# A change to a kernel

A Trainium2 kernel in raw Bass. Each change is traced through the code before it is run; then its result is given, and at the end why.

## The inputs

From the reference program:

~~~python
kernel_name = 'mk_hybrid_d2_jaxref_r4_5d9b63'
~~~

The reference program's inputs, by name, type and shape:

~~~text
L0_attn_a_x: float32 [8, 512, 256]
L0_attn_a_W_q: float32 [256, 256]
L0_attn_a_W_k: float32 [256, 256]
L0_attn_a_W_v: float32 [256, 256]
L0_attn_a_W_o: float32 [256, 256]
L0_attn_a_W_down_kv: float32 [256, 64]
L0_attn_a_W_up_k: float32 [64, 256]
L0_attn_a_W_up_v: float32 [64, 256]
L0_attn_b_Wqkv: float32 [256, 768]
L0_attn_b_Wo: float32 [256, 256]
L0_ffn_Wg: float32 [256, 256]
L0_ffn_bg: float32 [256]
L0_ffn_We: float32 [8, 256, 256]
L0_ffn_be: float32 [8, 256]
L1_attn_a_qkv_w: float32 [768, 256]
L1_attn_a_out_w: float32 [256, 256]
L1_attn_a_out_b: float32 [256]
L1_attn_b_w_dk: float32 [256, 128]
L1_attn_b_b_dk: float32 [128]
L1_attn_b_w_dv: float32 [256, 128]
L1_attn_b_b_dv: float32 [128]
L1_attn_b_w_uk: float32 [128, 256]
L1_attn_b_b_uk: float32 [256]
L1_attn_b_w_uv: float32 [128, 256]
L1_attn_b_b_uv: float32 [256]
L1_attn_b_w_o: float32 [256, 256]
L1_attn_b_b_o: float32 [256]
L1_ffn_Wr: float32 [256, 8]
L1_ffn_W1: float32 [8, 256, 1024]
L1_ffn_W2: float32 [8, 1024, 256]
~~~

## The kernel

This version passes the check below. Parts that the changes do not touch are left out, as marked.

~~~python
from contextlib import ExitStack
import numpy as np
import concourse.bass as bass
from concourse import mybir
F32, BF16 = mybir.dt.float32, mybir.dt.bfloat16
I32, U32 = mybir.dt.int32, mybir.dt.uint32
ALU, ACT, AX = mybir.AluOpType, mybir.ActivationFunctionType, mybir.AxisListType
P = 128
NB, S, D = 8, 512, 256
H, HD = 16, 16
E = 8
F = 1024
T = NB * S
NT = T // P
EPS = 1e-5
def apart(eng, value, held):
    if isinstance(value, int):
        return value
    value = eng.to_reg(value)
    eng.wait_ge(held, 16)
    return value
HALF_TILES = NT // 2
CAP = T // E
HALF_SLOTS = T // 2 + E * P
EXPERT_TILES = HALF_SLOTS // P
CAP_SLOTS = E * CAP
ROW_W, STATS, RSTD_COL, GATE, TOKEN, TOKEN_LAST = D + 8, slice(D, D + 2), D + 2, D + 4, D + 5, D + 6
NO_TOKEN = 1 << 20
# ... lines 29 to 38 stand in the diff
def routed_small(nc, g, ins, results):
    X, MV, RSTD, XN, slot, weight = (g[n] for n in ("X", "MV", "RSTD", "XN", "slot", "weight"))
    ident, con, xe, ye = g["ident"], g["con"], g["xe"], g["ye"]
    RING, NQ = 8, NT // 4
    with ExitStack() as ctx:
        def sb(name, shape, dt):
            return ctx.enter_context(nc.sbuf_tensor(f"{g['layer']}_{name}", shape, dt))
        def sem(name):
            return nc.alloc_semaphore(f"{g['layer']}_{name}")
        psT = ctx.enter_context(nc.psum_tensor(f"{g['layer']}_turned", [P, 2, S], F32))
        psL = ctx.enter_context(nc.psum_tensor(f"{g['layer']}_logits_results", [P, 4, S], F32))
        psR = ctx.enter_context(nc.psum_tensor(f"{g['layer']}_ranks", [P, HALF_TILES, E], F32))
        psC = ctx.enter_context(nc.psum_tensor(f"{g['layer']}_totals", [P, HALF_TILES, E], F32))
        wg, bg = sb("wg", [P, 2, D], F32), sb("bg", [P, D], F32)
        we, be = sb("we", [P, 2, E * D], F32), sb("be", [P, E * D], F32)
        nmr = sb("nmr", [P, NT], F32)
        xnT, lg = sb("xnT", [P, 2, 2, S], F32), sb("lg", [P, 4, 2, D], F32)
        top, idx = sb("top", [P, 4, 8], F32), sb("idx", [P, 4, 8], U32)
        ntop, sums = sb("ntop", [P, NT], F32), sb("sums", [P, NT], F32)
        first, low3 = sb("first", [P, NT], U32), sb("low3", [P, HALF_TILES], U32)
        ex = sb("ex", [P, 2, D], F32)
        best, rank = sb("best", [P, HALF_TILES], F32), sb("rank", [P, HALF_TILES], F32)
        ohb = sb("ohb", [P, HALF_TILES, E], BF16)
        tot, inc = sb("tot", [P, E, HALF_TILES], F32), sb("inc", [P, E, HALF_TILES], F32)
        rk = sb("rk", [P, HALF_TILES, E], F32)
        cnt_i, blk, blk_inc = sb("cnt_i", [P, E], I32), sb("blk", [P, E], F32), sb("blk_inc", [P, E], F32)
        past, tef = sb("past", [P, EXPERT_TILES, E], F32), sb("tef", [P, EXPERT_TILES], F32)
        te = [sb(f"te{h}", [P, EXPERT_TILES], I32) for h in range(2)]
        xin, xT = sb("xin", [P, RING, D], F32), sb("xT", [P, 2, 2, P], F32)
        y, st = sb("y", [P, RING, D], F32), sb("st", [P, 4, 6], F32)
        gate_loaded, loaded = sem("gate_in"), sem("weights_in")
        root, rstd_done, xn_ready = sem("root"), sem("rstd_done"), sem("xn_ready")
        n_ready, n_taken = sem("normal_turned"), sem("normal_taken")
        l_ready, l_taken = sem("logits_ready"), sem("logits_taken")
        top_done, first_done, exp_done = sem("top_done"), sem("first_done"), sem("exp_done")
        steps, oh_ready, counted = sem("steps"), sem("one_hot_ready"), sem("counted")
        slots_ready, te_ready = sem("slots_ready"), sem("tile_experts_ready")
        scattered = [sem(f"dispatched{h}") for h in range(2)]
        x_loaded = [sem(f"x_loaded{i}") for i in range(RING)]
        y_stored = [sem(f"y_stored{i}") for i in range(RING)]
        t_ready, t_taken, y_ready, y_taken = sem("t_ready"), sem("t_taken"), sem("y_ready"), sem("y_taken")
        block = ctx.enter_context(nc.Block())
        TILES = 2 * EXPERT_TILES
        def place(n):
            return n // EXPERT_TILES, slice(n % EXPERT_TILES * P, n % EXPERT_TILES * P + P)
        def tile_experts(engine, ring):
            half, at = divmod(ring * RING, EXPERT_TILES)
            _, values = nc.values_load_multi_w_load_instructions(te[half][0:1, at:at + RING], engines=[engine], min_val=0,
                                                                 max_val=(E - 1) * D)
            return values
        @block.gpsimd
        def _(pool):
            pool.dma_start(we[:, :, :], ins["we"]).then_inc(loaded, 16)
            pool.dma_start(be[:, :], ins["be"]).then_inc(loaded, 16)
            pool.wait_ge(g["cleared"], 16 * CLEARS)
            for h in range(2):
                pool.wait_ge(slots_ready, h + 1)
                dispatch(pool, g, XN, xe[h], range(HALF_TILES * h, HALF_TILES * h + HALF_TILES), scattered[h],
                         t_taken if h else None)
            for r in range(RING):
                pool.wait_ge(y_stored[r], 16 * (EXPERT_TILES // RING))
            for q in range(NB // 2):
                results.gather(pool, q, y_taken, EXPERT_TILES + 4 * q)
        @block.sync
        def _(sp):
            sp.dma_start(wg[:, :, :], ins["wg"]).then_inc(gate_loaded, 16)
            sp.dma_start(bg[:, :], ins["bg"]).then_inc(gate_loaded, 16)
            def load(n):
                half, rows = place(n)
                if n % EXPERT_TILES == 0:
                    sp.wait_ge(scattered[half], 16 * HALF_TILES)
                if n >= RING:
                    sp.wait_ge(t_ready, n - RING + 1)
                sp.dma_start(xin[:, n % RING, :], xe[half][rows, :]).then_inc(x_loaded[n % RING], 16)
            def store(n):
                half, rows = place(n)
                sp.wait_ge(y_taken, n + 1)
                sp.dma_start(ye[half][rows, :], y[:, n % RING, :]).then_inc(y_stored[n % RING], 16)
            for n in range(RING):
                load(n)
            for n in range(TILES):
                store(n)
                if n + RING < TILES:
                    load(n + RING)
            for r in range(RING):
                sp.wait_ge(y_stored[r], 16 * (TILES // RING))
        @block.tensor
        def _(pe):
            def turn_normal(q):
                pe.wait_ge(xn_ready, 4 * q + 4)
                for c in range(2):
                    if q:
                        pe.wait_ge(n_taken, 2 * q + (c - 1))
                    for t in range(4):
                        last = pe.transpose(psT[:, c, t * P:(t + 1) * P], XN[:, 4 * q + t, c * P:(c + 1) * P], ident[:, :])
                    last.then_inc(n_ready, 1)
            def score(q):
                pe.wait_ge(n_taken, 2 * q + 2)
                for pair in range(2):
                    n = 2 * q + pair
                    if n >= 4:
                        pe.wait_ge(l_taken, n - 3)
                    for t in range(2):
                        tok = (2 * pair + t) * P
                        for c in range(2):
                            last = pe.matmul(psL[:, n % 4, t * D:(t + 1) * D], xnT[:, q % 2, c, tok:tok + P], wg[:, c, :],
                                             start=(c == 0), stop=(c == 1))
                    last.then_inc(l_ready, 1)
            def count(h):
                pe.wait_ge(oh_ready, h + 1)
                flat = ohb[:, :, :].rearrange("p t e -> p (t e)")
                pe.matmul(psR[:, :, :].rearrange("p t e -> p (t e)"), g["before"][:, :], flat, start=True,
                          stop=True).then_inc(counted, 1)
                pe.matmul(psC[:, :, :].rearrange("p t e -> p (t e)"), g["ones"][:, :], flat, start=True,
                          stop=True).then_inc(counted, 1)
            def turn(n):
                pe.wait_ge(x_loaded[n % RING], 16 * (n // RING + 1))
                if n >= 2:
                    pe.wait_ge(t_taken, n - 1)
                for c in range(2):
                    last = pe.transpose(psT[:, n % 2, c * P:(c + 1) * P], xin[:, n % RING, c * P:(c + 1) * P], ident[:, :])
                last.then_inc(t_ready, 1)
            def expert(n, at):
                pe.wait_ge(t_taken, n + 1)
                if n >= 2:
                    pe.wait_ge(y_taken, n - 1)
                for c in range(2):
                    last = pe.matmul(psL[:, n % 2, 0:D], xT[:, n % 2, c, :], we[:, c, bass.ds(at, D)], start=(c == 0),
                                     stop=(c == 1))
                last.then_inc(y_ready, 1)
            pe.wait_ge(gate_loaded, 32)
            turn_normal(0)
            for q in range(1, NQ):
                turn_normal(q)
                score(q - 1)
                if q == NQ // 2 + 1:
                    count(0)
            score(NQ - 1)
            pe.wait_ge(l_taken, 2 * NQ)
            count(1)
            pe.wait_ge(loaded, 32)
            turn(0)
            for ring in range(TILES // RING):
                pe.wait_ge(te_ready, ring * RING // EXPERT_TILES + 1)
                at = tile_experts(mybir.EngineType.PE, ring)
                for r in range(RING):
                    n = ring * RING + r
                    if n + 1 < TILES:
                        turn(n + 1)
                    expert(n, at[r])
        @block.scalar
        def _(act):
            act.activation(RSTD[:, 1, :], MV[:, :, 1], ACT.Sqrt, bias=g["eps"][:, :]).then_inc(root, 1)
            def normalise(q):
# ... lines 193 to 229 left out
        def _(dve):
# ... lines 231 to 235 left out
            def over_experts(ap):
                return ap.unsqueeze(2).to_broadcast([P, HALF_TILES, E])
            def over_tiles(ap):
                return ap.unsqueeze(1).to_broadcast([P, HALF_TILES, E])
            def top_logits(q):
                for pair in range(2):
                    n = 2 * q + pair
                    dve.wait_ge(l_ready, n + 1)
                    if n >= 4:
                        dve.wait_ge(exp_done, 2 * n - 6)
                    dve.tensor_tensor(lg[:, n % 4, :, :], psL[:, n % 4, :].rearrange("p (t d) -> p t d", t=2),
                                      bg[:, :].unsqueeze(1).to_broadcast([P, 2, D]), ALU.add).then_inc(l_taken, 1)
                    dve.wait_ge(l_taken, n + 1)
                    for t in range(2):
                        dve.max(top[:, 2 * pair + t, :], lg[:, n % 4, t, :]).then_inc(top_done, 1)
                    dve.wait_ge(top_done, 6 * n + 2)
                    for t in range(2):
                        k = 2 * pair + t
                        i = 4 * q + k
                        dve.max_index(idx[:, k, :], top[:, k, :], lg[:, n % 4, t, :]).then_inc(top_done, 1)
                        dve.tensor_scalar(ntop[:, i:i + 1], top[:, k, 0:1], -1.0, None, ALU.mult).then_inc(top_done, 1)
                dve.wait_ge(top_done, 12 * q + 12)
                dve.tensor_copy(first[:, 4 * q:4 * q + 4], idx[:, :, 0]).then_inc(first_done, 1)
            def slots(h):
                ts = slice(HALF_TILES * h, HALF_TILES * h + HALF_TILES)
                dve.wait_ge(first_done, (h + 1) * NQ // 2)
                link(dve.tensor_scalar(low3[:, :], first[:, ts], E - 1, None, ALU.bitwise_and))
                link(dve.tensor_copy(best[:, :], low3[:, :]))
                dve.tensor_tensor(ohb[:, :, :], over_tiles(con["up8"]), over_experts(best[:, :]), ALU.is_equal).then_inc(
                    oh_ready, 1)
                dve.wait_ge(counted, 2 * h + 2)
                link(dve.tensor_copy(tot[:, :, :], psC[:, :, :].rearrange("p t e -> p e t")))
                link(dve.tensor_tensor_scan(inc[:, :, :].rearrange("p e t -> p (e t)"), con["resets"],
                                            tot[:, :, :].rearrange("p e t -> p (e t)"), 0.0, ALU.mult, ALU.add))
                link(dve.tensor_scalar(cnt_i[:, :], inc[:, :, HALF_TILES - 1], float(P - 1), None, ALU.add))
                link(dve.tensor_scalar(cnt_i[:, :], cnt_i[:, :], P.bit_length() - 1, None, ALU.arith_shift_right))
                link(dve.tensor_copy(blk[:, :], cnt_i[:, :]))
                link(dve.tensor_tensor_scan(blk_inc[:, :], con["ones8"], blk[:, :], 0.0, ALU.mult, ALU.add))
                link(dve.tensor_tensor(blk[:, :], blk_inc[:, :], blk[:, :], ALU.subtract))
                link(dve.tensor_scalar(blk[:, :], blk[:, :], float(P), None, ALU.mult))
                link(dve.tensor_tensor(tot[:, :, :], inc[:, :, :], tot[:, :, :], ALU.subtract))
                link(dve.tensor_tensor(rk[:, :, :], psR[:, :, :], tot[:, :, :].rearrange("p e t -> p t e"), ALU.add))
                link(dve.tensor_tensor(rk[:, :, :], rk[:, :, :], over_tiles(blk[:, :]), ALU.add))
                link(dve.tensor_tensor(rk[:, :, :], rk[:, :, :], ohb[:, :, :], ALU.mult))
                link(dve.tensor_reduce(rank[:, :], rk[:, :, :], AX.X, ALU.add))
                dve.tensor_copy(slot[:, ts], rank[:, :]).then_inc(slots_ready, 1)
                link(dve.tensor_tensor(past[:, :, :], con["tiles"].unsqueeze(2).to_broadcast([P, EXPERT_TILES, E]),
                                       blk_inc[:, :].unsqueeze(1).to_broadcast([P, EXPERT_TILES, E]), ALU.is_ge))
                link(dve.tensor_reduce(tef[:, :], past[:, :, :], AX.X, ALU.add))
                link(dve.tensor_scalar(tef[:, :], tef[:, :], float(E - 1), float(D), ALU.min, ALU.mult))
                dve.tensor_copy(te[h][:, :], tef[:, :]).then_inc(te_ready, 1)
            def result(n, at):
                dve.wait_ge(y_ready, n + 1)
                if n >= RING:
                    dve.wait_ge(y_stored[n % RING], 16 * (n // RING))
                dve.tensor_tensor(y[:, n % RING, :], psL[:, n % 2, 0:D], be[:, bass.ds(at, D)], ALU.add).then_inc(y_taken, 1)
            dve.wait_ge(root, 1)
            dve.reciprocal(RSTD[:, 0, :], RSTD[:, 1, :]).then_inc(rstd_done, 1)
            dve.wait_ge(rstd_done, 1)
            dve.scalar_tensor_tensor(nmr[:, :], MV[:, :, 0], -1.0, RSTD[:, 0, :], ALU.mult, ALU.mult).then_inc(rstd_done, 1)
            dve.wait_ge(gate_loaded, 32)
            for h in range(2):
                for q in range(h * NQ // 2, (h + 1) * NQ // 2):
                    top_logits(q)
                slots(h)
            dve.wait_ge(exp_done, NT)
            link(dve.reciprocal(weight[:, :], sums[:, :]))
            dve.wait_ge(loaded, 32)
            for ring in range(TILES // RING):
                dve.wait_ge(te_ready, ring * RING // EXPERT_TILES + 1)
                at = tile_experts(mybir.EngineType.DVE, ring)
                for r in range(RING):
                    n = ring * RING + r
                    result(n, at[r])
                    if n >= TILES - RING and r % 2 == 1:
                        results.add(dve, r // 2, st)
class Results:
    capacity = False
    def __init__(self, nc, g):
        self.g, self.first_batch = g, NB // 2
        layer = g["layer"]
        self.gathered = [nc.alloc_semaphore(f"{layer}_gathered{q}") for q in range(NB)]
        self.scaled, self.added, self.stats, self.aggregated = (
            nc.alloc_semaphore(f"{layer}_{n}") for n in ("scaled", "added", "stats", "aggregated"))
    def gather(self, pool, q, paced_by=None, start=0):
        g = self.g
# ... lines 322 to 327 stand in the diff
    def scale(self, act, q):
        g = self.g
        act.wait_ge(self.gathered[q], 64)
        for i in range(4 * q, 4 * q + 4):
            act.activation(g["XN"][:, i, :], g["XN"][:, i, :], ACT.Relu, scale=g["weight"][:, i:i + 1]).then_inc(
                self.scaled, 1)
    def add(self, dve, q, st):
        g = self.g
        X, XN = g["X"], g["XN"]
        for t in range(4):
            i = 4 * q + t
            dve.wait_ge(self.scaled, 4 * q + t + 1)
            dve.tensor_tensor(X[:, i, :], X[:, i, :], XN[:, i, :], ALU.add).then_inc(self.added, 1)
        for t in range(4):
            dve.wait_ge(self.added, 4 * q + t + 1)
            dve.bn_stats(st[:, t, :], X[:, 4 * q + t, :]).then_inc(self.stats, 1)
        for t in range(4):
            dve.wait_ge(self.stats, 4 * q + t + 1)
            dve.bn_aggr(g["MV"][:, 4 * q + t, :], st[:, t, :]).then_inc(self.aggregated, 1)
class Rows:
    capacity, first_batch = True, 0
    def __init__(self, nc, g):
        self.g = g
        self.loaded = [nc.alloc_semaphore(f"{g['layer']}_rows_loaded{q}") for q in range(NB)]
    def load(self, sp, q):
        rows = self.g["next_rows"][4 * q * P:(4 * q + 4) * P, :].rearrange("(t p) d -> p t d", p=P)
        sp.dma_start(self.g["rows"][:, 4 * q:4 * q + 4, 0:D + 2], rows).then_inc(self.loaded[q], 16)
def routed_large(nc, g, ins, last_layer):
    X, XN, slot, rows = g["X"], g["XN"], g["slot"], g["rows"]
    token = TOKEN_LAST if last_layer else TOKEN
    to = ins["out"] if last_layer else g["next_rows"]
    WIDTH = D if last_layer else D + 2
    MV, RSTD, con = g["MV"], g["RSTD"], g["con"]
    GT = RANK_TILES
    FC = F // P
    QT = CAP // P
    with ExitStack() as ctx:
        def sb(name, shape, dt):
            return ctx.enter_context(nc.sbuf_tensor(f"{g['layer']}x_{name}", shape, dt))
        def sem(name):
            return nc.alloc_semaphore(f"{g['layer']}x_{name}")
        psT = ctx.enter_context(nc.psum_tensor(f"{g['layer']}x_turned", [P, 2, S], F32))
        psH = ctx.enter_context(nc.psum_tensor(f"{g['layer']}x_inner", [P, 2, S], F32))
        psY = ctx.enter_context(nc.psum_tensor(f"{g['layer']}x_logits_results", [P, 2, S], F32))
        psR = ctx.enter_context(nc.psum_tensor(f"{g['layer']}x_ranks", [P, GT, E], F32))
        psC = ctx.enter_context(nc.psum_tensor(f"{g['layer']}x_totals", [P, GT, E], F32))
        wg, xnT = sb("wg", [P, 2, E], F32), sb("xnT", [P, 2, 2, S], F32)
        lg, rk = sb("lg", [P, NT, E], F32), sb("rk", [P, GT, E], F32)
        over = sb("over", [P, GT, E], F32)
        ohb = sb("ohb", [P, GT, E], BF16)
        tot, inc = sb("tot", [P, E, GT + 1], F32), sb("inc", [P, E, GT + 1], F32)
        top, best, base, rank, keep, sums = (sb(n, [P, NT], F32) for n in ("top", "best", "base", "rank", "keep", "sums"))
        w1, w2 = sb("w1", [P, 2, 2, F], F32), sb("w2", [P, 2, FC, D], F32)
        xin, xT = sb("xin", [P, 2, QT, ROW_W], F32), sb("xT", [P, 2, 2, S], F32)
        xnn = sb("xnn", [P, 2, QT, D], F32)
        hT = sb("hT", [P, FC, S], F32)
        y, st = sb("y", [P, 2, QT, D + 2], F32), sb("st", [P, QT, 6], F32)
        scattered, slots_ready = sem("scattered"), sem("slots_ready")
        gate_loaded, root, rstd_done, xn_ready = sem("gate_loaded"), sem("root"), sem("rstd_done"), sem("xn_ready")
        n_ready, n_taken = sem("normal_turned"), sem("normal_taken")
        l_ready, l_taken = sem("logits_ready"), sem("logits_taken")
        oh_ready, counted, steps = sem("one_hot_ready"), sem("counted"), sem("steps")
        shifted, exp_done, gated = sem("shifted"), sem("exp_done"), sem("gated")
        w_loaded = [sem(f"w_loaded{i}") for i in range(2)]
        x_loaded = [sem(f"x_loaded{i}") for i in range(2)]
        sent = [sem(f"sent{i}") for i in range(2)]
        kept, xnn_ready = sem("kept"), sem("tokens_normal")
        y_added, y_stats, y_done = sem("y_added"), sem("y_stats"), sem("y_done")
        t_ready, t_taken = sem("t_ready"), sem("t_taken")
        h_ready, y_ready = sem("h_ready"), sem("y_ready")
        h_even, h_odd = sem("h_even_taken"), sem("h_odd_taken")
        block = ctx.enter_context(nc.Block())
        @block.gpsimd
        def _(pool):
# ... lines 402 to 408 stand in the diff
                    pool.wait_ge(y_added if last_layer else y_done, e * QT + (t + 1))
                    pool.indirect_dma_start(
                        out=to, out_offset=bass.IndirectOffsetOnAxis(ap=xin[:, e % 2, t, token:token + 1].bitcast(I32), axis=0),
                        in_=y[:, e % 2, t, 0:WIDTH], in_offset=None, bounds_check=T - 1, oob_is_err=False).then_inc(
                            sent[e % 2], 16)
        @block.sync
        def _(sp):
            def weights(e, p):
                sp.dma_start(w1[:, p, :, :], ins["w1"][e]).then_inc(w_loaded[p], 16)
                sp.dma_start(w2[:, p, :, :], ins["w2"][e]).then_inc(w_loaded[p], 16)
            def tokens(e, p):
                sp.dma_start(xin[:, p, :, :], g["cap_xe"][e * CAP:(e + 1) * CAP, :].rearrange("(q p) d -> p q d", p=P)).then_inc(
                    x_loaded[p], 16)
            sp.dma_start(wg[:, :, :], ins["wg"]).then_inc(gate_loaded, 16)
            for p in range(2):
                weights(p, p)
            for q in range(NB):
                keep_rows = to[4 * q * P:(4 * q + 4) * P, :].rearrange("(t p) d -> p t d", p=P)
                sp.dma_start(keep_rows, rows[:, 4 * q:4 * q + 4, 0:WIDTH]).then_inc(kept, 16)
            sp.wait_ge(scattered, 16 * NT)
            for p in range(2):
                tokens(p, p)
            for e in range(2, E):
                sp.wait_ge(y_ready, (e - 2) * QT + QT)
                weights(e, e % 2)
                sp.wait_ge(sent[e % 2], 16 * QT * (e // 2))
                tokens(e, e % 2)
            sp.wait_ge(kept, 16 * NB)
            for p in range(2):
                sp.wait_ge(sent[p], 16 * QT * (E // 2))
        @block.tensor
        def _(pe):
            def turn_normal(q):
                pe.wait_ge(xn_ready, 4 * q + 4)
                for c in range(2):
                    if q:
                        pe.wait_ge(n_taken, 2 * q + (c - 1))
                    for t in range(4):
                        last = pe.transpose(psT[:, c, t * P:(t + 1) * P], XN[:, 4 * q + t, c * P:(c + 1) * P], g["ident"][:, :])
                    last.then_inc(n_ready, 1)
            def score(q):
                pe.wait_ge(n_taken, 2 * q + 2)
                if q >= 2:
                    pe.wait_ge(l_taken, q - 1)
                for t in range(4):
                    for c in range(2):
                        last = pe.matmul(psY[:, q % 2, t * E:(t + 1) * E], xnT[:, q % 2, c, t * P:(t + 1) * P], wg[:, c, :],
                                         start=(c == 0), stop=(c == 1))
                last.then_inc(l_ready, 1)
            def count(n):
                pe.wait_ge(oh_ready, n + 1)
                flat = ohb[:, :, :].rearrange("p t e -> p (t e)")
                pe.matmul(psR[:, :, :].rearrange("p t e -> p (t e)"), g["before"][:, :], flat, start=True,
                          stop=True).then_inc(counted, 1)
                pe.matmul(psC[:, :, :].rearrange("p t e -> p (t e)"), g["ones"][:, :], flat, start=True,
                          stop=True).then_inc(counted, 1)
            pe.wait_ge(gate_loaded, 16)
            turn_normal(0)
            turn_normal(1)
            score(0)
            turn_normal(2)
            score(1)
            score(2)
            count(0)
            for n in range(1, NT // GT):
                turn_normal(2 * n + 1)
                score(2 * n + 1)
                if 2 * n + 2 < NB:
                    turn_normal(2 * n + 2)
                    score(2 * n + 2)
                count(n)
            def turn(j, p):
                n = j * 2 + p
                pe.wait_ge(xnn_ready, n * QT + QT)
                for c in range(2):
                    if not (isinstance(n, int) and n == 0):
                        pe.wait_ge(t_taken, n * 2 + (c - 1))
                    for t in range(QT):
                        last = pe.transpose(psT[:, c, t * P:(t + 1) * P], xnn[:, p, t, c * P:(c + 1) * P], g["ident"][:, :])
                    last.then_inc(t_ready, 1)
            def inner(j, p):
                n = j * 2 + p
                pe.wait_ge(w_loaded[p], j * 32 + 32)
                pe.wait_ge(t_taken, n * 2 + 2)
                for f in range(FC):
                    if not (isinstance(n, int) and n == 0 and f < 2):
                        pe.wait_ge(h_even if f % 2 == 0 else h_odd, n * (FC // 2) + f // 2)
                    for c in range(2):
                        last = pe.matmul(psH[:, f % 2, :], w1[:, p, c, f * P:(f + 1) * P], xT[:, p, c, :],
                                         start=(c == 0), stop=(c == 1))
                    last.then_inc(h_ready, 1)
            def outer(j, p):
                n = j * 2 + p
                if n == 0:
                    pe.wait_ge(l_taken, NB)
                pe.wait_ge(h_even, n * (FC // 2) + FC // 2)
                pe.wait_ge(h_odd, n * (FC // 2) + FC // 2)
                for t in range(QT):
                    if not (isinstance(n, int) and n == 0 and t < 2):
                        pe.wait_ge(y_added, n * QT + (t - 1))
                    for f in range(FC):
                        last = pe.matmul(psY[:, t % 2, 0:D], hT[:, f, t * P:(t + 1) * P], w2[:, p, f, :],
                                         start=(f == 0), stop=(f == FC - 1))
# ... lines 512 to 526 left out
        def _(act):
# ... lines 528 to 539 left out
            exps(NT // GT - 1)
# ... lines 541 to 564 left out
        def _(dve):
# ... lines 566 to 572 left out
            def over_tiles(ap):
                return ap.unsqueeze(1).to_broadcast([P, GT, E])
# ... lines 575 to 582 left out
            def one_hot(n):
                ts = slice(GT * n, GT * n + GT)
                dve.wait_ge(l_taken, 2 * n + 2)
                link(dve.tensor_reduce(top[:, ts], lg[:, ts, :], AX.X, ALU.max))
                dve.tensor_tensor(over[:, :, :], lg[:, ts, :], over_experts(top[:, ts], GT), ALU.subtract).then_inc(shifted, 1)
                link(dve.tensor_tensor(rk[:, :, :], lg[:, ts, :], over_experts(top[:, ts], GT), ALU.is_ge))
                link(dve.tensor_tensor(rk[:, :, :], rk[:, :, :], over_tiles(con["down8"]), ALU.mult))
                link(dve.tensor_reduce(best[:, ts], rk[:, :, :], AX.X, ALU.max))
                dve.tensor_tensor(ohb[:, :, :], over_tiles(con["down8"]), over_experts(best[:, ts], GT), ALU.is_equal).then_inc(
                    oh_ready, 1)
                link(dve.tensor_scalar(base[:, ts], best[:, ts], -float(CAP), float(CAP * E), ALU.mult, ALU.add))
                if n:
                    link(dve.tensor_copy(tot[:, :, 0:1], inc[:, :, GT:GT + 1]))
            def slots(n):
                ts = slice(GT * n, GT * n + GT)
                dve.wait_ge(exp_done, n + 1)
                link(dve.tensor_reduce(sums[:, ts], over[:, :, :], AX.X, ALU.add))
                dve.reciprocal(rows[:, ts, GATE], sums[:, ts]).then_inc(gated, 1)
                dve.wait_ge(counted, 2 * n + 2)
                link(dve.tensor_copy(tot[:, :, 1:GT + 1], psC[:, :, :].rearrange("p t e -> p e t")))
# ... lines 603 to 605 left out
                link(dve.tensor_tensor(rk[:, :, :], psR[:, :, :], tot[:, :, 1:GT + 1].rearrange("p e t -> p t e"), ALU.add))
# ... lines 607 to 611 left out
                dve.tensor_tensor(slot[:, ts], rank[:, ts], keep[:, ts], ALU.add).then_inc(slots_ready, 1)
            if not last_layer:
                link(dve.tensor_copy(rows[:, :, TOKEN].bitcast(I32), g["ids"][:, 0:NT]))
                link(dve.tensor_copy(rows[:, :, TOKEN_LAST].bitcast(I32), g["ids"][:, NT:2 * NT]))
            else:
                link(dve.tensor_copy(rows[:, :, TOKEN_LAST].bitcast(I32), g["ids"][:, 0:NT]))
# ... lines 618 to 624 left out
            for n in range(NT // GT):
# ... lines 626 to 650 left out
            def outputs(j, p):
                n = j * 2 + p
                for t in range(QT):
                    dve.wait_ge(y_ready, n * QT + (t + 1))
                    if t == 0 and j:
                        dve.wait_ge(sent[p], j * (16 * QT))
# ... lines 657 to 668 left out
CON = [("up8", E), ("down8", E), ("ones8", E), ("resets", E * HALF_TILES), ("tiles", EXPERT_TILES),
       ("resets_carry", E * (RANK_TILES + 1))]
CON_WIDTH = sum(n for _, n in CON)
def global_tensors(nc, ctx):
    def sb(name, shape, dt):
        return ctx.enter_context(nc.sbuf_tensor(name, shape, dt))
    rows = sb("X", [P, NT, ROW_W], F32)
    g = {"rows": rows, "X": rows[:, :, 0:D], "MV": rows[:, :, STATS],
         "RSTD": rows[:, :, RSTD_COL:RSTD_COL + 2].rearrange("p t c -> p c t"), "ids": sb("ids", [P, 2 * NT], I32),
         "ident": sb("ident_sb", [P, P], F32), "identb": sb("identb", [P, P], BF16), "eps": sb("eps", [P, 1], F32),
         "before": sb("before", [P, P], BF16), "ones": sb("ones", [P, P], BF16),
         "con_sb": sb("con_sb", [P, CON_WIDTH], F32),
         "cleared": nc.alloc_semaphore("cleared"),
         "xe": [nc.dram_tensor(f"dispatched{h}", [HALF_SLOTS, D], F32, kind="Internal").ap() for h in range(2)],
         "ye": [nc.dram_tensor(f"results{h}", [HALF_SLOTS, D], F32, kind="Internal").ap() for h in range(2)],
         "cap_xe": nc.dram_tensor("cap_dispatched", [CAP_SLOTS, ROW_W], F32, kind="Internal").ap(),
         "next_rows": nc.dram_tensor("next_rows", [T, D + 2], F32, kind="Internal").ap()}
# ... lines 686 to 690 left out
def clears(g, zeros):
    def clear(xe):
        n, width = xe.shape[0] // P, xe.shape[1]
        return lambda eng: eng.dma_start(xe.rearrange("(a p) d -> p a d", p=P),
                                         zeros[:, 0:width].unsqueeze(1).to_broadcast([P, n, width])).then_inc(g["cleared"], 16)
    return [clear(g["xe"][0]), clear(g["xe"][1]), clear(g["cap_xe"])]
def routed_layer(nc, g, ins, capacity, last_layer=False, then=None):
    with ExitStack() as ctx:
        def sb(name, shape, dt):
            return ctx.enter_context(nc.sbuf_tensor(f"{g['layer']}_{name}", shape, dt))
        g = dict(g, XN=sb("XN", [P, NT, D], F32), slot=sb("slot", [P, NT], I32), weight=sb("weight", [P, NT], F32))
# ... lines 702 to 708 left out
def shape_constants():
    rows = {"up8": np.arange(E), "down8": E - np.arange(E), "ones8": np.ones(E),
            "resets": (np.arange(E * HALF_TILES) % HALF_TILES != 0),
            "tiles": np.arange(EXPERT_TILES),
            "resets_carry": (np.arange(E * (RANK_TILES + 1)) % (RANK_TILES + 1) != 0)}
    row = np.concatenate([rows[n] for n, _ in CON]).astype(np.float32)
# ... lines 715 to 718 left out
def prepare(nc, g, w, folded):
# ... lines 720 to 724 left out
    with ExitStack() as ctx:
        X, MV = g["X"], g["MV"]
        before = ctx.enter_context(nc.sbuf_tensor("before_f", [P, P], F32))
        st = ctx.enter_context(nc.sbuf_tensor("st", [P, NT, 6], F32))
# ... lines 729 to 736 left out
        def sem(name):
            return nc.alloc_semaphore(f"fold_{name}")
# ... lines 739 to 812 left out
        def _(pool):
            pool.memset(g["eps"][:, :], EPS)
            pool.memset(g["ones"][:, :], 1.0)
            pool.memset(g["rows"][:, :, GATE:ROW_W], 0.0)
        @block.vector
        def _(dve):
# ... lines 819 to 822 left out
            dve.wait_ge(bns_done, NT)
            for i in range(NT):
# ... lines 825 to 834 left out
            dve.tensor_copy(g["before"][:, :], before[:, :])
def mha_layer(nc, g, ins, decay, scale, project_q, biased, aside=(), results=None):
    X, MV, RSTD = g["X"], g["MV"], g["RSTD"]
# ... lines 838 to 841 left out
    FIRST = results.first_batch if results else NB
# ... lines 843 to 853 left out
    elif project_q:
# ... lines 855 to 878 left out
    XN = 4 if project_q else 8
# ... lines 880 to 889 left out
    RING = 3 if decay else 4
# ... lines 891 to 909 left out
    with ExitStack() as ctx:
        def sb(name, shape, dt):
            return ctx.enter_context(nc.sbuf_tensor(f"{g['layer']}_{name}", shape, dt))
        def sem(name):
            return nc.alloc_semaphore(f"{g['layer']}_{name}")
# ... lines 915 to 971 left out
        tiles = {"wq": wq, "wk": wk, "wv": wv, "wo": wo, "tab": tab}
        if decay:
            tiles["corr"] = corr
        if biased:
            tiles["kb"], tiles["xb"] = kb, xb
        def rows_of(nb, o, c, v):
            return scr[((nb * 2 + "kq".index(o)) * NV + v) * 2 + c]
        def wait_parts(eng, nb, j):
            n = nb * NCH + j
            if n >= RING:
                eng.wait_ge(scr_written[n % RING], 48 * (n // RING))
        def rotary_sums(eng, nb, j):
            if decay:
                return
            eng.wait_ge(rot_done, nb * 8 + (2 * j + 2))
            eng.tensor_tensor(sh[:, j % 2, :], sh[:, j % 2, :], tab[:, 1, :], ALU.mult).then_inc(sin_done, 1)
            eng.wait_ge(sin_done, nb * NCH + (j + 1))
            eng.tensor_tensor(fc[:, j % 2, :], fc[:, j % 2, :], sh[:, j % 2, :], ALU.add).then_inc(sum_done, 1)
        def first_part(eng, nb, j):
            if decay:
                eng.wait_ge(rot_done, nb * 8 + (j + 1))
            else:
                eng.wait_ge(sum_done, nb * NCH + (j + 1))
            wait_parts(eng, nb, j)
            eng.tensor_copy(parts[:, (nb * NCH + j) % RING, 0, :], fc[:, j % 2, :]).then_inc(p0_done, 1)
            eng.wait_ge(p0_done, nb * NCH + (j + 1))
            eng.tensor_tensor(rr[:, (nb * NCH + j) % RING, :], fc[:, j % 2, :], parts[:, (nb * NCH + j) % RING, 0, :], ALU.subtract).then_inc(r1_done, 1)
        def last_part(eng, nb, j):
            eng.wait_ge(p1_done, nb * NCH + (j + 1))
            eng.tensor_tensor(parts[:, (nb * NCH + j) % RING, 2, :], rr[:, (nb * NCH + j) % RING, :], parts[:, (nb * NCH + j) % RING, 1, :],
# ... lines 1002 to 1004 left out
        def _(sp):
            if late_rows:
                results.load(sp, 0)
            for name, src in ins["load"]:
                sp.dma_start(tiles[name][:], src).then_inc(loaded_by[name], 16)
# ... lines 1010 to 1017 left out
            def write_parts(nb, j):
# ... lines 1019 to 1021 left out
                rows = rows_of(nb, o, c, v).rearrange("(j d) (h t) -> (d h) j t", d=16, h=8)
                for first, i, n in ((0, 0, 3), (3, 1, 2), (5, 2, 1)):
# ... lines 1024 to 1027 left out
                    sp.dma_start(rows[:, first:first + n, :], src).then_inc(scr_written[slot], 16)
# ... lines 1029 to 1077 left out
        def _(pe):
            def work(tag, b, nb, name, halves=(0, 1)):
# ... lines 1080 to 1094 left out
                elif kind in "kq":
# ... lines 1096 to 1098 left out
                elif kind == "v":
# ... lines 1100 to 1104 left out
                elif kind == "mT":
# ... lines 1106 to 1110 left out
                elif kind == "OT":
# ... lines 1112 to 1114 left out
                elif kind == "aT":
                    for t in range(4):
                        last = pe.transpose(psM[:, m, t * P:(t + 1) * P], attn[:, t, n * P:(n + 1) * P], ident[:, :])
                elif kind == "Wo":
# ... lines 1119 to 1189 left out
            def body(tag, b):
                for s in range(64):
# ... lines 1192 to 1195 left out
                    if o % 4 == PV_AT:
                        if s > PV_AT:
                            value_sums(b, s // 4 - 1)
                        elif tag != "first":
                            value_sums(b - 1, 15)
                    for at, name in USES:
                        if name in ORDER[tag]:
# ... lines 1203 to 1205 left out
                            elif BEGIN.get(name) == s:
# ... lines 1207 to 1215 left out
        def _(act):
            def roots(tiles):
                act.activation(RSTD[:, 1, tiles], MV[:, tiles, 1], ACT.Sqrt, bias=g["eps"][:, :]).then_inc(root, 1)
            if late_rows:
                act.wait_ge(results.loaded[0], 16)
            roots(slice(0, READY) if results else slice(0, NT))
# ... lines 1222 to 1225 left out
            def take(tag, b, nb, name):
# ... lines 1227 to 1232 left out
                elif kind in "kq":
# ... lines 1234 to 1241 left out
                elif kind == "v":
# ... lines 1243 to 1246 left out
                elif kind == "mT":
# ... lines 1248 to 1275 left out
            if results:
                roots(slice(READY, NT))
# ... lines 1278 to 1283 left out
            def body(tag, b):
                for s in range(64):
# ... lines 1286 to 1295 left out
                    if o == PV_AT + 1:
                        if grp:
                            take_heads(b, grp - 1)
                        elif tag != "first":
# ... lines 1300 to 1316 left out
        def _(dve):
            def rstds(n, tiles):
                dve.wait_ge(root, n)
                dve.reciprocal(RSTD[:, 0, tiles], RSTD[:, 1, tiles]).then_inc(rstd_done, 1)
                dve.wait_ge(rstd_done, n)
            rstds(1, slice(0, READY) if results else slice(0, NT))
            def normalise(nb, t):
# ... lines 1324 to 1328 left out
                for c in range(2):
                    half = slice(c * P, (c + 1) * P)
                    dve.tensor_scalar(xn[:, t, half].rearrange("p (a y h) -> p h y a", a=8, y=2),
                                      X[:, i, half].rearrange("p (h y a) -> p h y a", y=2, a=8), MV[:, i, 0:1],
# ... lines 1333 to 1418 left out
            for j in range(NCH):
# ... lines 1420 to 1426 left out
                elif j % 2:
# ... lines 1428 to 1444 left out
            if results:
                rstds(2, slice(READY, NT))
# ... lines 1447 to 1521 left out
def single_head_layer(nc, g, ins, results):
# ... lines 1523 to 1525 left out
    with ExitStack() as ctx:
# ... lines 1527 to 1530 left out
        def sem(name):
            return nc.alloc_semaphore(f"{g['layer']}_{name}")
# ... lines 1533 to 1542 left out
        READY = 4 * results.first_batch
# ... lines 1544 to 1557 left out
        def _(pe):
            pe.wait_ge(loaded, 16 * len(LOADS))
            def work(b, p, i):
# ... lines 1561 to 1567 left out
                elif i < 4:
# ... lines 1569 to 1642 left out
        def _(act):
            def roots(tiles):
                act.activation(RSTD[:, 1, tiles], MV[:, tiles, 1], ACT.Sqrt, bias=g["eps"][:, :]).then_inc(root, 1)
            roots(slice(0, READY))
            def take(b, p, i):
# ... lines 1648 to 1653 left out
                elif i < 4:
# ... lines 1655 to 1700 left out
            results.scale(act, results.first_batch)
            body(0, 0)
            for q in range(results.first_batch + 1, NB):
# ... lines 1704 to 1706 left out
            roots(slice(READY, NT))
# ... lines 1708 to 1713 left out
        def _(dve):
            def rstds(n, tiles):
                dve.wait_ge(root, n)
                dve.reciprocal(RSTD[:, 0, tiles], RSTD[:, 1, tiles]).then_inc(rstd_done, 1)
# ... lines 1718 to 1771 left out
            for q in range(results.first_batch, NB - 2):
# ... lines 1773 to 1776 left out
            rstds(2, slice(READY, NT))
# ... lines 1778 to 1783 left out
        def _(pool):
            for q in range(results.first_batch, NB):
# ... lines 1786 to 1830 left out
def tables():
# ... lines 1832 to 1846 left out
    token = np.arange(T, dtype=np.int32).reshape(NT, P).T
    return {**t, "zeros": blank.view(np.float32), "ids": np.concatenate([token, np.full_like(token, NO_TOKEN)], 1)}
def layouts(L0_attn_a_x, L0_attn_a_W_q, L0_attn_a_W_k, L0_attn_a_W_v, L0_attn_a_W_o, L0_attn_a_W_down_kv,
# ... lines 1850 to 1853 left out
    tiles = L0_attn_a_x.reshape(NB, 4, P, D).transpose(0, 2, 1, 3)
    q, k, v = (L0_attn_b_Wqkv[:, i * D:(i + 1) * D] for i in range(3))
    cq, ck, cv = (L1_attn_a_qkv_w[i * D:(i + 1) * D] for i in range(3))
    return {
        "x": tiles,
# ... lines 1859 to 1888 left out
~~~

## The check

Each version is built for the chip and then run in the instruction-level simulator with its race detector on. The run must end, and the outputs must be finite and agree with the reference within bounds. A version can fail by a data race, a semaphore race, a deadlock, NaN or inf, wrong values, a read of memory that it has not written, or a refusal by the build. The simulator fills memory that was never written with NaN and refuses most reads of bytes that still belong to an earlier tile. The race detector takes semaphore waits and drains, with what follows from them, as order. Queue order serves between TensorE's matmuls and transposes, except in the row-tile case below; on another engine it does not order a compute instruction's write after an earlier compute instruction's read, whatever the distance. It also counts as data races, when nothing orders them, two engines on one PSUM bank and 32-partition quadrant, reads included; two matmuls from different row tiles of one tiling mode into one bank and quadrant; and two Pool instructions in which different Q7 cores both read or both write the same 16 partitions, the cores being counted from each operand's start partition. A wait on an engine's compute instruction covers its earlier compute instructions. Most reads of SBUF or PSUM bytes last written under another tensor's name are refused, padding included.

## Change 1, to the kernel above

~~~diff
--- before.py
+++ after.py
@@ -29,10 +29,13 @@
 BIG = 65536.0
 CLEARS = 3
 RANK_TILES = 8
-def dispatch(pool, g, rows, xe, tiles, scattered, paced_by=None):
+UNDER_WAY = 3
+def dispatch(pool, g, rows, xe, tiles, scattered, paced_by=None, sent=0):
     for n, i in enumerate(tiles):
         if paced_by:
             pool.wait_ge(paced_by, n + 1)
+        elif sent + n >= UNDER_WAY:
+            pool.wait_ge(scattered, 16 * (sent + n - UNDER_WAY + 1))
         pool.indirect_dma_start(out=xe, out_offset=bass.IndirectOffsetOnAxis(ap=g["slot"][:, i:i + 1], axis=0),
                                 in_=rows[:, i, :], in_offset=None, bounds_check=xe.shape[0] - 1,
                                 oob_is_err=False).then_inc(scattered, 16)
@@ -322,6 +325,9 @@
         for n, i in enumerate(range(4 * q, 4 * q + 4)):
             if paced_by:
                 pool.wait_ge(paced_by, start + n + 1)
+            elif n >= UNDER_WAY or q > self.first_batch:
+                last = n - UNDER_WAY
+                pool.wait_ge(self.gathered[q if last >= 0 else q - 1], 16 * (last + 1 if last >= 0 else last + 5))
             pool.indirect_dma_start(out=g["XN"][:, i, :], out_offset=None, in_=g["ye"][q // (NB // 2)],
                                     in_offset=bass.IndirectOffsetOnAxis(ap=g["slot"][:, i:i + 1], axis=0)).then_inc(
                 self.gathered[q], 16)
@@ -402,7 +408,7 @@
             pool.wait_ge(g["cleared"], 16 * CLEARS)
             for n in range(NT // GT):
                 pool.wait_ge(slots_ready, n + 1)
-                dispatch(pool, g, rows, g["cap_xe"], range(GT * n, GT * n + GT), scattered)
+                dispatch(pool, g, rows, g["cap_xe"], range(GT * n, GT * n + GT), scattered, sent=GT * n)
             pool.wait_ge(kept, 16 * NB)
             for e in range(E):
                 for t in range(QT):
~~~

### Trace

1. Hunks, in order.
 - `UNDER_WAY = 3` is new. `dispatch` takes `sent=0` and, when not paced, waits on its own `scattered` semaphore for `16 * (sent + n - UNDER_WAY + 1)` before an indirect DMA. No buffer changes.
 - `Results.gather`, when not paced, waits on `self.gathered[q]` or `self.gathered[q - 1]`.
 - `routed_large` passes `sent=GT * n` with one `scattered` semaphore over all 32 tiles.
 No PSUM bank, shape, operand or allocation changes, so no space sum is needed.

2. Constants: T = 4096, NT = 32, HALF_TILES = 16, EXPERT_TILES = (2048 + 1024) / 128 = 24, GT = 8, CAP = 512, NB = 8.

3. Can the new waits in `dispatch` hang? In `routed_small`, h = 0 has `paced_by` None and `sent` 0. Trips n = 0, 1, 2 do not wait. n = 3 waits for 16 with 48 issued, n = 8 waits for 96 with 128 issued, and n = 15 waits for 208 with 240 issued. Each target is below what is already issued. h = 1 is paced by `t_taken` and keeps its old path. In `routed_large`, group 1 with n = 0 waits for 16 * 6 = 96 with 128 issued; the last trip, 24 + 7 = 31, waits for 464 with 496 issued. No hang arises here.

4. Can the gather waits hang or index badly? `first_batch` is NB // 2 = 4. Calls with q = 0..3 from `routed_small` pass `y_taken` and skip the branch. In the single-head layer's loop `for q in range(results.first_batch, NB)`, q = 4 with n = 0..2 does not wait. For n = 3, `last` is 0 and the target is `gathered[4]` at 16, with 48 issued. For q = 5: n = 0 gives `last` = -3, `gathered[4]` at 32; n = 1 gives 48; n = 2 gives 64; n = 3 gives `gathered[5]` at 16. q = 7 repeats this on `gathered[6]` and `gathered[7]`. All indices exist and every target is reachable. The call in this loop is in lines left out, but its batches are those. This closes as free of deadlock.

5. Are data orders lost? No wait is removed. The loader still has `sp.wait_ge(scattered[half], 16 * HALF_TILES)`, the large layer still has `sp.wait_ge(scattered, 16 * NT)`, and scaling still has `act.wait_ge(self.gathered[q], 64)`. Each is the full total, so every scatter or gather has landed before its reader. Values and memory reads stay as they were.

6. Can different increments meet one of the new waits? Take h = 0, n = 3. Three DMAs, tiles 0, 1 and 2, are issued with `.then_inc(scattered, 16)` on one semaphore. Nothing waits between them. The Pool queue then waits for 16. The Trainium skill's DMA page says that SWDGE runs one DMA over up to 16 engines that finish independently, each posting +1. It also says that two DMAs in flight sharing a semaphore let a partial total be met by a later DMA's early increments. The 16 may therefore be fifteen from tile 0 and one from tile 1.

7. Does queue order on Pool close that? The same page says DMAs through one queue are not ordered in completion, and nothing orders them across the 16 engines. Pool's issue order is not completion order. At n = 4 the wait for 32 has tiles 0..3 issued, and only some 16 of their 64 increments are known to have landed. Again several sets meet it. No line closes this.

8. Does the surrounding code use partial totals this way harmlessly? Pool's `wait_ge(y_stored[r], 16 * (EXPERT_TILES // RING))` waits for 48. The fourth store on slot r needs `y_taken`, whose `result(n)` first waits for `y_stored[n % RING]` at 16 * (n // RING) = 48, so no fourth increment can arrive before 48. That is one DMA in flight per semaphore. `x_loaded` is likewise one semaphore per ring slot: a refill follows `t_ready`, which follows the earlier load's wait. Those partial totals are unambiguous, unlike the new ones.

9. The large layer has the same fault: before trip 3, three scatters share `scattered`, and the wait for 16 is open to all three. The gather repeats it at q = 4, n = 3 on `gathered[4]`. At q = 5, n = 0, `gathered[4]` at 32 can be met by mixtures of its last three gathers. The n = 2 wait for 64 is a full total and is clean.

10. Weighing: deadlock, bounds and values close. The remaining fault is present on every run that reaches an unpaced dispatch: the wait for a partial total while up to three unordered DMAs increment the same semaphore. The data is still protected by the full-total waits, so no data race or wrong value should come first. The forecast is a semaphore race, first met at whichever unpaced `dispatch` or gather runs first. The doubt is whether the detector treats one software DMA queue's completions as ordered, which the stated hardware rules do not support.

Verdict before the run: it fails with a semaphore race (chance of passing: 17 in 100).

### Result

The version failed with a semaphore race.

~~~text
SemaphoreRace: Pool (I-10833) waits for semaphore $130 experts1_dispatched0 >= 16, which can be met by Pool (I-10824) (incremented it to 16) and also by Pool (I-10830) (incremented it to 48): on hardware the wait may pass after either.
~~~

## Trying a fix

Step 6 found this fault: Pool (I-10833) is the n = 3 wait for 16 on experts1_dispatched0. I-10824 raises it to 16 and I-10830 to 48, so they are tiles 0 and 2. Each wait must count every issued transfer; step 9 names the same slip in `gather` and `routed_large`.

~~~diff
--- before.py
+++ after.py
@@ -35,6 +35,6 @@
         if paced_by:
             pool.wait_ge(paced_by, n + 1)
-        elif sent + n >= UNDER_WAY:
-            pool.wait_ge(scattered, 16 * (sent + n - UNDER_WAY + 1))
+        elif sent + n and (sent + n) % UNDER_WAY == 0:
+            pool.wait_ge(scattered, 16 * (sent + n))
         pool.indirect_dma_start(out=xe, out_offset=bass.IndirectOffsetOnAxis(ap=g["slot"][:, i:i + 1], axis=0),
                                 in_=rows[:, i, :], in_offset=None, bounds_check=xe.shape[0] - 1,
@@ -326,7 +326,6 @@
             if paced_by:
                 pool.wait_ge(paced_by, start + n + 1)
-            elif n >= UNDER_WAY or q > self.first_batch:
-                last = n - UNDER_WAY
-                pool.wait_ge(self.gathered[q if last >= 0 else q - 1], 16 * (last + 1 if last >= 0 else last + 5))
+            elif n % UNDER_WAY == 0 and (n or q > self.first_batch):
+                pool.wait_ge(self.gathered[q if n else q - 1], 16 * (n or 4))
             pool.indirect_dma_start(out=g["XN"][:, i, :], out_offset=None, in_=g["ye"][q // (NB // 2)],
                                     in_offset=bass.IndirectOffsetOnAxis(ap=g["slot"][:, i:i + 1], axis=0)).then_inc(
~~~

Dispatch now waits at 48, 96 and so on, exactly what has been issued; gather waits at 64 on the previous batch and at 48 on its own. Later increments are issued after the wait, so no other set meets it. At most three unpaced transfers stay under way. No semaphore or buffer is added, and each target is already issued, so none can hang. The residual risk lies in left-out lines around the late gathers. Chance of passing: 92 in 100.

The patched version passed the check.

The pass confirms that waiting for all that is issued clears the message; no hunk was tested alone and no chip run was made. It cures the fault with more order than needed: the sliding window is given up, and at each new wait every transfer issued so far on that semaphore must land before the next is issued. "Each wait must count every issued transfer" is too strong: one semaphore per place in flight would also serve. No further printed place needs mending.

## Why change 1 failed

The deciding rule is in the Trainium skill's DMA page: a DMA's 16 engines finish independently, so with several DMAs in flight on one semaphore a partial total does not show which one landed. Before the change nothing waited for a partial total here.

On a chip the wait is just as ambiguous, but it only paces: the data's readers wait for full totals. At worst more scatters are under way than intended.

The trace in hindsight. Steps 6 and 7 decided it. Step 5 rightly kept the data safe through the full totals.

Two steps count too few. Step 10 says "up to three unordered DMAs", but by step 7's own count only 16 of 64 increments are known when the wait at n = 4 begins, and those 16 may be spread so that all four of tiles 0..3 are still in flight. Step 9's "its last three gathers" is short in the same way: all four gathers of q = 4 may be in the mixture.

The result settles the doubt in step 10 for this wait on a partial total: here the checker does not treat the increments of the DMAs in flight on one software queue as ordered. Step 9's further places in the large layer and the gather were not reported; the patched version has neither. Step 4 leaned on the unprinted call in the single-head loop, and said so.

To carry over. When a change adds a wait to pace DMAs that share a semaphore, check that every increment outside its target is ordered after the wait or after the increments that the target counts. A target equal to all that has been issued so far meets this where later DMAs are issued only after the wait. A smaller target with several unordered DMAs in flight does not; one semaphore per place in flight is another way.
